# A change to a kernel

A Trainium2 kernel in raw Bass. Each change is traced through the code before it is run; then its result is given, and at the end why.

## The inputs

The reference program's inputs, by name, type and shape:

~~~text
x: float32 [32, 128, 128]
ctx_1024: float32 [32, 128, 128]
L0_attn_ddlerp_w: float32 [128, 128]
L0_attn_mix_r: float32 [128]
L0_attn_mix_k: float32 [128]
L0_attn_mix_v: float32 [128]
L0_attn_mix_g: float32 [128]
L0_attn_mix_w: float32 [128]
L0_attn_r_w: float32 [128, 128]
L0_attn_k_w: float32 [128, 128]
L0_attn_v_w: float32 [128, 128]
L0_attn_g_w: float32 [128, 128]
L0_attn_w_w: float32 [128, 128]
L0_attn_out_w: float32 [128, 128]
L0_attn_gn_weight: float32 [128]
L0_attn_gn_bias: float32 [128]
L0_xattn_wq_w: float32 [128, 1024]
L0_xattn_wq_b: float32 [1024]
L0_xattn_wk_w: float32 [128, 1024]
L0_xattn_wk_b: float32 [1024]
L0_xattn_wv_w: float32 [128, 1024]
L0_xattn_wv_b: float32 [1024]
L0_xattn_mk: float32 [1, 128, 1024]
L0_xattn_mv: float32 [1, 128, 1024]
L0_xattn_wo_w: float32 [1024, 128]
L0_xattn_wo_b: float32 [128]
L0_ffn_router_w: float32 [8, 128]
L0_ffn_w1: float32 [8, 512, 128]
L0_ffn_b1: float32 [8, 512]
L0_ffn_w2: float32 [8, 128, 512]
L0_ffn_b2: float32 [8, 128]
L1_attn_mask: int32 [2, 256]
L1_attn_Wq: float32 [128, 128]
L1_attn_Wk: float32 [128, 128]
L1_attn_Wv: float32 [128, 128]
L1_attn_gq: float32 [8]
L1_attn_bq: float32 [8]
L1_attn_gk: float32 [8]
L1_attn_bk: float32 [8]
L1_attn_Wo: float32 [128, 128]
L1_attn_bo: float32 [128]
L1_xattn_W_proj: float32 [128, 128]
L1_xattn_b_proj: float32 [128]
L1_ffn_weight: float32 [128, 128]
L1_ffn_bias: float32 [128]
L1_ffn_delta_w: float32 [128, 4]
L1_ffn_delta_act: float32 [1]
~~~

## The kernel

This version passes the check below. Parts that the changes do not touch are left out, as marked.

~~~python
from contextlib import ExitStack
import concourse.bass as bass
from concourse import mybir
F32 = mybir.dt.float32
F32R = mybir.dt.float32r
BF16 = mybir.dt.bfloat16
U32 = mybir.dt.uint32
I32 = mybir.dt.int32
ALU = mybir.AluOpType
ACT = mybir.ActivationFunctionType
AX = mybir.AxisListType
D = 128
T = 128
SEQS = 32
GS = 4
GROUPS = SEQS // GS
N = GS * T
H = 16
DH = D // H
# ... lines 20 to 22 left out
E = 8
# ... lines 24 to 33 left out
def bcast(ap, axis, n):
    shape = list(ap.shape)
    shape.insert(axis, n)
    return ap.unsqueeze(axis).to_broadcast(shape)
CAP = SEQS * T + T
TILES = 2 * SEQS * T // T + E - 1
ROWS = E * CAP + (TILES + 2) * T
SLOTS = 16
UNITS = SLOTS * GROUPS
# ... lines 43 to 48 left out
    BLOCKS += [("local", _g), ("self", _g + 2)]
BLOCKS += [("local", GROUPS - 2), ("local", GROUPS - 1)]
# ... lines 51 to 60 stand in the diff
def group_from(starts, slot, offset):
    return starts.index(slot - offset) if slot - offset in starts else None
def uses_of(table, first, last):
    order = {}
    for s in range(first, last):
        for name, offset in table.items():
            g = group_at(s, offset)
# ... lines 68 to 71 left out
SEMS = (
# ... lines 73 to 79 left out
    "c_thin", "c_th", "c_sel", "c_pos", "c_sc",
    "m_tab", "m_zero", "m_zd", "m_w1h", "m_w1l", "in_m0", "in_m1", "in_m2", "in_m3", "in_m4", "in_m5",
# ... lines 82 to 90 stand in the diff
    "h_wo", "h_add",
)
def decoder(nc, d):
    ctx = ExitStack()
    with ctx:
        S = {n: ctx.enter_context(nc.semaphore(n)) for n in SEMS}
# ... lines 97 to 101 left out
        P = ctx.enter_context(nc.psum_tensor("P", [128, 8, 512], F32))
        xs = nc.dram_tensor("scr_xs", (ROWS, D), F32, kind="Internal").ap()
        ys = nc.dram_tensor("scr_ys", (TILES * T, D), F32, kind="Internal").ap()
        xres = nc.dram_tensor("scr_x", (SEQS, T, D), F32, kind="Internal").ap()
        def sb(name, shape, dt=F32):
            return ctx.enter_context(nc.sbuf_tensor(name, shape, dt))
# ... lines 108 to 122 left out
        slot_out = sb("slot_out", [128, 2, SEQS], U32)
        gate_a = sb("gate_a", [128, SEQS])
        gate_b = sb("gate_b", [128, SEQS])
# ... lines 126 to 134 left out
        ri = sb("ri", [128, 3, 8])
        dve_steps = [0]
        st_steps = [0]
        def link(eng, ins):
            dve_steps[0] += 1
            ins.then_inc(S["dve"], 1)
            eng.wait_ge(S["dve"], dve_steps[0])
        def b3(t):
            return t.rearrange("p (b t) -> p b t", b=GS)
# ... lines 144 to 175 left out
        def ln_heads(dve, k, seqs, src, mv_sem):
            before = st_steps[0]
            for b in seqs:
                nc.vector.bn_stats(st[:, k, b, :], src[:, b, :]).then_inc(S["ln_st"], 1)
            st_steps[0] += len(seqs)
            for n, b in enumerate(seqs):
                dve.wait_ge(S["ln_st"], before + n + 1)
                nc.vector.bn_aggr(mvs[:, k, b, :], st[:, k, b, :]).then_inc(S[mv_sem], 1)
        def ln_eps(dve, k, lo, hi, mv_sem, mv_count, ve_sem):
            dve.wait_ge(S[mv_sem], mv_count)
            nc.vector.tensor_scalar(ve[:, k, lo:hi], mvs[:, k, lo:hi, 1], LN_EPS, None, ALU.add).then_inc(S[ve_sem], 1)
# ... lines 187 to 189 left out
        def ln_tails(dve, k, seqs, src, dst, rs_sem, rs_count, done):
            dve.wait_ge(S[rs_sem], rs_count)
            for b in seqs:
# ... lines 193 to 209 stand in the diff
                    eng.dma_start(dst[tuple(slice(None) for _ in dst.shape)], src).then_inc(S[sem], 16)
        def first_phase():
            own = ExitStack()
            def sb1(name, shape, dt=F32):
                return own.enter_context(nc.sbuf_tensor(name, shape, dt))
# ... lines 215 to 252 left out
            hn = sb1("hn", [128, 4, 64])
# ... lines 254 to 264 left out
            gate = sb1("gate", [128, GS, E])
# ... lines 266 to 277 left out
            bank7 = P[:, 7, :]
            def filled(name, g):
                return b7[name, g] + 1
# ... lines 281 to 315 left out
            def sync_program(sp):
                sp.dma_start(x1[:, :, :], d["x"][rows(0)].rearrange("b t c -> t b c")).then_inc(S["in_x1"], 16)
                load(sp, loads_a, "ld_a")
                for s in range(FIRST, LAST):
# ... lines 320 to 325 left out
                    if g is not None:
                        sp.wait_ge(S["b7_read"], filled("r", g))
# ... lines 328 to 331 left out
                    if g is not None:
                        sp.wait_ge(S["b7_read"], filled("v", g))
# ... lines 334 to 336 left out
                    for half, offset in ((0, -29), (1, -27)):
                        g = group_at(s, offset)
                        if g is not None:
                            part = slice(4 * half, 4 * half + 4)
                            sp.wait_ge(S["st_v"], 16 * g + 16)
                            if g:
                                sp.wait_ge(S["a_o"], g)
                                if half:
                                    sp.wait_ge(S["b7"], filled("og", g - 1))
# ... lines 346 to 372 left out
            def pool_program(pool):
                nc.gpsimd.memset(zero[:, :], 0.0)
                for s in range(FIRST, LAST + 16):
# ... lines 376 to 379 left out
                    if g is not None:
                        pool.wait_ge(S["b7_read"], filled("norm", g))
# ... lines 382 to 393 left out
                    for j in range(DH):
                        g = group_at(s, -25 + j)
                        if g is not None:
                            pool.wait_ge(S["b7_read"], filled("k", g))
# ... lines 398 to 419 left out
            def tensor_program(pe):
# ... lines 421 to 434 left out
                for s in range(FIRST, LAST):
                    if s == -23:
                        pe.wait_ge(S["su_dve"], 1)
                        nc.tensor.transpose(P[:, 5, 0:128], wfq, ident[:, :]).then_inc(S["su_pe"], 1)
# ... lines 439 to 543 left out
                    done = max(0, min(i + 1, UNITS))
                    chunk = qk_chunk(s)
                    if chunk:
                        g, c, keys = chunk
                        if done:
                            pe.wait_ge(S["b_pts"], 2 * done - 1)
# ... lines 550 to 556 left out
                        else:
                            pe.wait_ge(S["b7_read"], filled("xt", g))
# ... lines 559 to 725 left out
            def vector_program(dve):
# ... lines 727 to 736 left out
                for s in range(FIRST, LAST):
# ... lines 738 to 831 left out
                    if g is not None:
                        home = xb[:, g % 3, :, :]
# ... lines 834 to 859 left out
                    if g is not None:
# ... lines 861 to 863 left out
                        dve.wait_ge(S["b7_read"], filled("lg", g))
# ... lines 865 to 883 left out
                    if g is not None:
                        here = slice(GS * g, GS * g + GS)
                        dve.wait_ge(S["b7"], filled("cum", g))
# ... lines 887 to 890 left out
                        dve.wait_ge(S["b7_read"], filled("cum", g))
# ... lines 892 to 903 left out
                    if chunk:
# ... lines 905 to 910 left out
                        nc.vector.tensor_tensor(V[:, b, part], P[:, 5, :], bv[:, part], ALU.add).then_inc(S["b_v"], 1)
# ... lines 912 to 939 left out
        def spread_homes():
            def sb_spread(name, shape):
                return ctx.enter_context(nc.sbuf_tensor(name, shape, F32))
# ... lines 943 to 945 left out
        def second_phase(homes):
            own = ExitStack()
            def sb2(name, shape, dt=F32):
                return own.enter_context(nc.sbuf_tensor(name, shape, dt))
# ... lines 950 to 983 left out
            qS, kS, xnE, vD, vE, kTe = homes
# ... lines 985 to 994 left out
            def sync_program(sp):
# ... lines 996 to 1002 left out
                for v in nc.values_load_multi_w_load_instructions(ends[0:1, 0:E + 1], engines=[mybir.EngineType.SP],
                                                                  min_val=0, max_val=ROWS - T,
                                                                  skip_runtime_bounds_check_because=IN_RANGE)[1]:
                    sp.dma_start(xs[bass.ds(v, T), :], zero[:, :]).then_inc(S["m_zd"], 16)
# ... lines 1007 to 1042 left out
            def tensor_program(pe):
                def transposed(t):
# ... lines 1045 to 1047 left out
                    nc.tensor.transpose(P[:, t % 2, 0:128], xt[:, t % LOADS, :], ident[:, :]).then_inc(S["m_xt"], 1)
# ... lines 1049 to 1058 left out
                def turned(t):
# ... lines 1060 to 1092 left out
            def scalar_program(act):
# ... lines 1094 to 1098 left out
                def high(t):
# ... lines 1100 to 1102 left out
                    nc.scalar.copy(xh[:, t % 2, :], P[:, t % 2, 0:128]).then_inc(S["m_xh"], 1)
# ... lines 1104 to 1118 left out
            def vector_program(dve):
# ... lines 1120 to 1166 left out
                e1, e2 = {}, {}
# ... lines 1168 to 1204 left out
        def third_phase(homes):
            own = ExitStack()
            def sb3(name, shape, dt=F32):
                return own.enter_context(nc.sbuf_tensor(name, shape, dt))
            qS, kS, xnE, vD, vE, kTe = homes
            HOMES = 6
            xb = sb3("xh3", [128, HOMES, GS, 128])
            ya = sb3("ya", [128, GS, 128])
            yb = sb3("yb", [128, GS, 128])
            xnD = sb3("xnD", [128, GS, 128])
            xTd = sb3("xTd", [128, N])
            qkv = sb3("qkv", [128, GS, 384])
            qkq = sb3("qkq", [128, GS, 256])
            qTd = sb3("qTd", [128, 2, 4, N])
            kTd = sb3("kTd", [128, 2, 4, N])
# ... lines 1220 to 1226 stand in the diff
            xf = sb3("xf", [128, GS, 128])
            xfT = sb3("xfT", [128, N])
            q3 = [sb3(f"q{k}", [128, GS, 128]) for k in range(3)]
            small = [sb3(f"qs{k}", [128, GS * NB]) for k in range(3)]
            hn = sb3("hn3", [128, 3, 128])
            h7 = {}
            for s in range(FIRST_H, LAST_H):
                for starts, table in ((SELF_AT, BANK7S), (LOCAL_AT, BANK7L)):
                    for name, offset in table.items():
                        g = group_from(starts, s, offset)
                        if g is not None:
                            h7[name, g] = len(h7)
            bank7 = P[:, 7, :]
            scores = P[:, 0:2, :].rearrange("p k (m n) -> p k m n", m=4)
            scoresT = P[:, 2:4, :].rearrange("p k (m n) -> p k m n", m=4)
# ... lines 1242 to 1249 stand in the diff
                return slice(GS * g, GS * g + GS)
            def home(g):
                return xb[:, g % HOMES, :, :]
            def self_at(s, offset):
                return group_from(SELF_AT, s, offset)
            def local_at(s, offset):
                return group_from(LOCAL_AT, s, offset)
            def unit(u):
                kind, g = BLOCKS[u // 8]
                return kind == "local", g, (u % 8) // 2, u % 2
            def pass_of(u):
# ... lines 1261 to 1267 stand in the diff
                        sp.dma_start(home(g), xres[rows(g)].rearrange("b t c -> t b c"))\
                          .then_inc(S[f"in_xh{g % HOMES}"], 16)
                    g = local_at(s, -8)
                    if g is not None:
# ... lines 1272 to 1276 left out
                        for j in range(4):
                            for b in range(GS):
# ... lines 1279 to 1285 stand in the diff
                          .then_inc(S[f"st_o{g % 2}"], 16)
# ... lines 1287 to 1307 stand in the diff
                            nc.gpsimd.affine_select(e[:, :, 0:64], e[:, :, 0:64], [[0, 8], [1, 64]], ALU.is_ge, 0.0,
                                                    base=64, channel_multiplier=-1).then_inc(S["h_sel"], 1)
# ... lines 1310 to 1324 stand in the diff
                            pool.wait_ge(S["h_pv"], SELF_AT[g - 2] + 8)
# ... lines 1326 to 1336 stand in the diff
                                pool.wait_ge(S["h_pv"], LOCAL_AT[g - 1] + 2 * b + 2)
                            nc.gpsimd.tensor_copy(vE[:, b, :, 0:DH],
                                                  ctk[:, g % 2, b, :].rearrange("p (h c) -> p h c", c=DH))\
                              .then_inc(S["e_vm"], 1)
# ... lines 1341 to 1350 stand in the diff
                          .then_inc(S["f_yb"], 1)
            def tensor_program(pe):
                def bank7_free(name, g):
                    if h7[name, g]:
                        pe.wait_ge(S["h7_read"], h7[name, g])
                def transposed(src):
                    for b in range(GS):
                        m = nc.tensor.transpose(bank7[:, b * T:(b + 1) * T], src[:, b, :], ident[:, :])
                    m.then_inc(S["h7"], 1)
# ... lines 1360 to 1376 stand in the diff
                        local, g, b, r = unit(u)
                        q, k = (qTe, kTe[:, g % 2]) if local else (qTd[:, g % 2], kTd[:, g % 2])
# ... lines 1379 to 1388 left out
                    if 0 <= s < UNITS_H:
# ... lines 1390 to 1395 left out
                        if local:
                            pe.wait_ge(S["h7_read"], filled(f"e{b}", g))
                            pe.wait_ge(S[f"in_kt{g % 2}"], 16 * 4 * GS * (g // 2 + 1))
                        else:
                            pe.wait_ge(S["h7_read"], filled(f"qt{2 * r + 1}", g))
                    if 0 <= u < UNITS_H:
                        pe.wait_ge(S["h_q2"], u + 1)
                        if u:
                            pe.wait_ge(S["h_exp"], u)
                    for j in (0, 2):
                        for n in range(2):
# ... lines 1407 to 1411 left out
                            if 0 <= u < UNITS_H:
# ... lines 1413 to 1415 left out
                                    m.then_inc(S["h_st"], 1)
# ... lines 1417 to 1428 stand in the diff
                            pe.wait_ge(S["d_vm"], g + 1)
                        v = vE if local else vD[:, g % 2]
# ... lines 1431 to 1437 stand in the diff
                    if 0 <= u < UNITS_H:
                        local, g, b, r = unit(u)
# ... lines 1440 to 1460 stand in the diff
                    g = self_at(s, BANK7S["dxt"])
                    if g is not None:
                        bank7_free("dxt", g)
                        pe.wait_ge(S["d_xn"], GS * g + GS)
                        transposed(xnD)
                    for b in range(GS):
                        g = self_at(s, BANK7S[f"qkv{b}"])
                        if g is not None:
                            bank7_free(f"qkv{b}", g)
                            nc.tensor.matmul(bank7[:, 0:384], xTd[:, b * T:(b + 1) * T], wD[:, :], start=True,
                                             stop=True).then_inc(S["h7"], 1)
                    for a in range(4):
                        g = self_at(s, BANK7S[f"kt{a}"])
                        if g is not None:
                            bank7_free(f"kt{a}", g)
                            pe.wait_ge(S["d_qkn"], 2 * g + 2)
# ... lines 1477 to 1481 left out
                    for b in range(GS):
                        g = local_at(s, BANK7L[f"e{b}"])
                        if g is not None:
# ... lines 1485 to 1490 left out
                            m.then_inc(S["h7"], 1)
                    g = local_at(s, BANK7L["ft"])
                    if g is not None:
                        bank7_free("ft", g)
                        pe.wait_ge(S["f_xq"], g + 1)
                        transposed(xf)
                    g = local_at(s, BANK7L["fmm"])
                    if g is not None:
                        bank7_free("fmm", g)
                        for b in range(GS):
                            m = nc.tensor.matmul(bank7[:, b * T:(b + 1) * T], xfT[:, b * T:(b + 1) * T], wqT[:, :],
                                                 start=True, stop=True)
                        m.then_inc(S["h7"], 1)
            def scalar_program(act):
                def got(name, g):
# ... lines 1506 to 1512 stand in the diff
                        if n >= 2:
                            act.wait_ge(S["h_wo"], n - 1)
                        nc.scalar.copy(oTh[:, n % 2, :], oT_bank).then_inc(S["h_oth"], 1)
# ... lines 1516 to 1524 stand in the diff
                        if u >= 2:
                            act.wait_ge(S["h_st"], u - 1)
                        dst = qm[:, u % 2, :, :].rearrange("p t q -> p (t q)")
                        if unit(u)[0]:
                            nc.scalar.activation(dst, qm_bank, ACT.Copy, scale=gbs[:, 7:8]).then_inc(S["h_q2"], 1)
# ... lines 1530 to 1536 stand in the diff
                            act.wait_ge(S["h_back"], u - 1)
                        nc.scalar.copy(ot[:, u % 2, :, :].rearrange("p t q -> p (t q)"), pv_bank)\
                          .then_inc(S["h_ot"], 1)
                    g = self_at(s, BANK7S["dxt"])
                    if g is not None:
                        got("dxt", g)
                        nc.scalar.copy(xTd[:, :], bank7).then_inc(S["h7_read"], 1)
                    for b in range(GS):
                        g = self_at(s, BANK7S[f"qkv{b}"])
                        if g is not None:
                            got(f"qkv{b}", g)
                            if g and b == 0:
# ... lines 1549 to 1557 stand in the diff
                        if g is not None:
                            got(f"kt{a}", g)
                            if g >= 2:
                                act.wait_ge(S["h_st"], SELF_AT[g - 2] + 8)
                            nc.scalar.activation(kTd[:, g % 2, a, :], bank7, ACT.Identity, bias=gbs[:, 5:6],
                                                 scale=gbs[:, 2:3]).then_inc(S["h7_read"], 1)
                        g = self_at(s, BANK7S[f"qt{a}"])
                        if g is not None:
                            got(f"qt{a}", g)
                            if g >= 2:
                                act.wait_ge(S["h_s"], SELF_AT[g - 2] + 8)
                            nc.scalar.activation(qTd[:, g % 2, a, :], bank7, ACT.Identity, bias=gbs[:, 1:2],
                                                 scale=gbs[:, 0:1]).then_inc(S["h7_read"], 1)
                    for b in range(GS):
                        g = local_at(s, BANK7L[f"e{b}"])
                        if g is not None:
# ... lines 1574 to 1576 left out
                            nc.scalar.activation(qTe[:, :, b * T:(b + 1) * T],
                                                 bank7.rearrange("p (a n) -> p a n", a=4), ACT.Copy,
                                                 scale=gbs[:, 6:7]).then_inc(S["h7_read"], 1)
                    g = local_at(s, BANK7L["ft"])
                    if g is not None:
                        got("ft", g)
                        nc.scalar.copy(xfT[:, :], bank7).then_inc(S["h7_read"], 1)
            def vector_program(dve):
                quant = quantise_parts(dve, xf, xf, GS, sfac[:, 4:5], q3, small)
                nc.vector.tensor_tensor(gbs[:, 4:5], gbs[:, 0:1], mask4[:, 1:2], ALU.add)
# ... lines 1587 to 1594 stand in the diff
                        dve.wait_ge(S["h_wo"], n + 1)
                        if local:
                            dve.wait_ge(S["e_xb"], GS * g + b + 1)
                        else:
                            dve.wait_ge(S["d_xb"], g + 1)
                        nc.vector.tensor_tensor(home(g)[:, b, :], home(g)[:, b, :], wo_bank, ALU.add)\
                          .then_inc(S["h_add"], 1)
                        dve.wait_ge(S["h_add"], n + 1)
                    if 0 <= s < UNITS_H:
                        local, g, b, r = unit(s)
                        dve.wait_ge(S["h_s"], s + 1)
# ... lines 1606 to 1617 stand in the diff
                                dve.wait_ge(S["h_t"], LOCAL_AT[g - 1] + 2 * b + 2)
                            nc.vector.tensor_scalar(xnE[:, b, :, 0:DH],
                                                    home(g)[:, b, :].rearrange("p (h c) -> p h c", c=DH),
                                                    mvs[:, 1, b, 0:1], rstd[:, 1, b:b + 1], ALU.subtract, ALU.mult)\
                              .then_inc(S["e_xn"], 1)
# ... lines 1623 to 1703 stand in the diff
                    sync_program(sp)
# ... lines 1705 to 1769 left out
~~~

## The check

Each version is built for the chip and then run in the instruction-level simulator with its race detector on. The run must end, and the outputs must be finite and agree with the reference within bounds. A version can fail by a data race, a semaphore race, a deadlock, NaN or inf, wrong values, a read of memory that it has not written, or a refusal by the build. The simulator fills memory that was never written with NaN and refuses most reads of bytes that still belong to an earlier tile. The race detector takes semaphore waits and drains, with what follows from them, as order. Queue order serves between TensorE's matmuls and transposes, except in the row-tile case below; on another engine it does not order a compute instruction's write after an earlier compute instruction's read, whatever the distance. It also counts as data races, when nothing orders them, two engines on one PSUM bank and 32-partition quadrant, reads included; two matmuls from different row tiles of one tiling mode into one bank and quadrant; and two Pool instructions in which different Q7 cores both read or both write the same 16 partitions, the cores being counted from each operand's start partition. A wait on an engine's compute instruction covers its earlier compute instructions. Most reads of SBUF or PSUM bytes last written under another tensor's name are refused, padding included.

## Change 1, to the kernel above

~~~diff
--- before.py
+++ after.py
@@ -51,10 +51,10 @@
 SELF_AT = [8 * BLOCKS.index(("self", _g)) for _g in range(GROUPS)]
 LOCAL_AT = [8 * BLOCKS.index(("local", _g)) for _g in range(GROUPS)]
 UNITS_H = 8 * len(BLOCKS)
-BANK7S = {"dxt": -21, "qkv0": -19, "qkv1": -17, "qkv2": -15, "qkv3": -13, "kt0": -8, "qt0": -7, "kt1": -6, "qt1": -5,
+BANK7S = {"dxt": -22, "qkv0": -21, "qkv1": -20, "qkv2": -19, "qkv3": -18, "kt0": -8, "qt0": -7, "kt1": -6, "qt1": -5,
           "kt2": -4, "qt2": -3, "kt3": -2, "qt3": -1}
-BANK7L = {"e0": -4, "e1": -2, "e2": 0, "e3": 2, "ft": 22, "fmm": 23}
-FIRST_H, LAST_H = -36, UNITS_H + 18
+BANK7L = {"e0": -4, "e1": -2, "e2": 0, "e3": 2, "ft": 23, "fmm": 24}
+FIRST_H, LAST_H = -42, UNITS_H + 19
 def group_at(slot, offset):
     g, r = divmod(slot - offset, SLOTS)
     return g if r == 0 and 0 <= g < GROUPS else None
@@ -82,9 +82,9 @@
     "st_m0", "st_m1", "st_m2", "st_m3",
     "m_xt", "m_xh", "m_xl", "m_up", "m_hb", "m_hg", "m_tr", "m_ht", "m_dn", "m_y",
     "m_pad", "in_g",
-    "h7", "h7_read", "in_xh0", "in_xh1", "in_xh2", "in_xh3", "in_xh4", "in_xh5", "in_ya", "in_ctk0", "in_ctk1",
+    "h7", "h7_read", "in_xh0", "in_xh1", "in_xh2", "in_xh3", "in_xh4", "in_xh5", "in_ya0", "in_ya1", "in_ya2", "in_ya3", "in_ctk0", "in_ctk1",
     "in_kt0", "in_kt1", "st_o0", "st_o1",
-    "d_cmb", "d_mv", "d_ve", "d_rs", "d_xn", "d_xb", "d_sq", "d_qkn", "d_vm", "su_g",
+    "d_cmb", "d_mv", "d_ve", "d_rs", "d_xn", "d_xb", "d_sq", "d_inv", "d_qkn", "d_vm", "su_g",
     "e_mv", "e_ve", "e_rs", "e_xn", "e_xb", "e_vm",
     "f_mv", "f_ve", "f_rs", "f_xn", "f_yb", "f_xq",
     "h_s", "h_half", "h_max", "h_t", "h_q2", "h_st", "h_exp", "h_sel", "h_pv", "h_ot", "h_back", "h_on", "h_tr", "h_oth",
@@ -193,17 +193,24 @@
                 nc.vector.tensor_scalar(dst[:, b, :], src[:, b, :], mvs[:, k, b, 0:1], rstd[:, k, b:b + 1],
                                         ALU.subtract, ALU.mult).then_inc(S[done], 1)
         ALL = range(GS)
-        def inv_sqrt(dve, v, y, t):
+        def inv_sqrt_guess(dve, v, y, t):
             link(dve, nc.vector.tensor_scalar(t.bitcast(I32), v.bitcast(I32), 1, None,
                                               ALU.arith_shift_right))
             link(dve, nc.vector.tensor_scalar(y.bitcast(I32), t.bitcast(I32), -1.0, float(0x5F3759DF),
                                               ALU.mult, ALU.add))
+        def inv_sqrt_step(dve, v, y, t, done=None):
+            link(dve, nc.vector.scalar_tensor_tensor(out=t, in0=y, scalar=-0.5, in1=y,
+                                                     op0=ALU.mult, op1=ALU.mult))
+            link(dve, nc.vector.tensor_tensor(t, t, v, ALU.mult))
+            m = nc.vector.scalar_tensor_tensor(out=y, in0=t, scalar=1.5, in1=y, op0=ALU.add, op1=ALU.mult)
+            if done:
+                m.then_inc(S[done], 1)
+            else:
+                link(dve, m)
+        def inv_sqrt(dve, v, y, t):
+            inv_sqrt_guess(dve, v, y, t)
             for _ in range(3):
-                link(dve, nc.vector.scalar_tensor_tensor(out=t, in0=y, scalar=-0.5, in1=y,
-                                                         op0=ALU.mult, op1=ALU.mult))
-                link(dve, nc.vector.tensor_tensor(t, t, v, ALU.mult))
-                link(dve, nc.vector.scalar_tensor_tensor(out=y, in0=t, scalar=1.5, in1=y,
-                                                         op0=ALU.add, op1=ALU.mult))
+                inv_sqrt_step(dve, v, y, t)
         def load(eng, loads, sem):
             with nc.allow_non_contiguous_dma(reason="weights, once"):
                 for dst, src in loads:
@@ -1220,7 +1227,7 @@
             qTe = sb3("qTe", [128, 4, N])
             ctk = sb3("ctk", [128, 2, GS, 128])
             qm = sb3("qm", [128, 2, 2, T])
-            et = sb3("et", [128, 3, 2, 4, T])
+            et = sb3("et", [128, 4, 2, 4, T])
             ot = sb3("ot", [128, 2, 2, T])
             on3 = sb3("on3", [128, 2, 128])
             oTh = sb3("oTh", [128, 2, 128])
@@ -1242,8 +1249,8 @@
             qm_bank = P[:, 4, 0:2 * T]
             oT_bank = P[:, 4, 2 * T:3 * T]
             pv_bank = P[:, 5, 0:2 * T]
+            wo_bank = P[:, 5, 2 * T:3 * T]
             turned = P[:, 6, 0:2 * T]
-            wo_bank = P[:, 6, 2 * T:3 * T]
             def filled(name, g):
                 return h7[name, g] + 1
             def rows(g):
@@ -1261,7 +1268,7 @@
                 return u // 2
             def sync_program(sp):
                 for s in range(FIRST_H, LAST_H):
-                    g = self_at(s, -36)
+                    g = self_at(s, -42)
                     if g is not None:
                         if g >= HOMES:
                             sp.wait_ge(S[f"st_o{g % 2}"], 16 * ((g - HOMES) // 2 + 1))
@@ -1279,7 +1286,7 @@
                                 sp.dma_start(kTe[32 * j:32 * j + DH, g % 2, :, b * T:(b + 1) * T],
                                              d["ctxT"][GS * g + b].rearrange("(a j r) t -> j r a t", a=4, j=4)[j])\
                                   .then_inc(S[f"in_kt{g % 2}"], 16)
-                    g = local_at(s, 24)
+                    g = local_at(s, 26)
                     if g is not None:
                         sp.wait_ge(S["h7_read"], filled("fmm", g))
                         sp.dma_start(d["out"][rows(g)].rearrange("b t c -> t b c"), home(g))\
@@ -1287,21 +1294,13 @@
                 for k in range(2):
                     sp.wait_ge(S[f"st_o{k}"], 16 * (GROUPS // 2))
             def pool_program(pool):
+                v, y = hn[:, 0, :], hn[:, 1, :]
+                y3 = y.rearrange("p (b g) -> p b g", b=GS)
                 for s in range(FIRST_H, LAST_H):
-                    for k in range(4):
-                        g = self_at(s, -32 + k)
-                        if g is not None:
-                            if g:
-                                pool.wait_ge(S["d_cmb"], 2 * GS * g)
-                            at = GS * g + k
-                            for h, y in enumerate((ya, yb)):
-                                pool.indirect_dma_start(y[:, k, :], None, ys,
-                                                        bass.IndirectOffsetOnAxis(slot_out[:, h, at:at + 1], 0))\
-                                    .then_inc(S["in_ya"], 16)
                     u = s - 2
                     if 0 <= u < UNITS_H:
                         pool.wait_ge(S["h_exp"], u + 1)
-                        e = et[:, u % 3, :, :, :].rearrange("p k m q -> p (k m) q")
+                        e = et[:, u % 4, :, :, :].rearrange("p k m q -> p (k m) q")
                         if unit(u)[0]:
                             nc.gpsimd.affine_select(e[:, :, 64:T], e[:, :, 64:T], [[0, 8], [-1, 64]], ALU.is_ge, 0.0,
                                                     base=0, channel_multiplier=1)
@@ -1310,15 +1309,37 @@
                         else:
                             nc.gpsimd.affine_select(e, e, [[0, 8], [1, T]], ALU.is_ge, 0.0, base=0,
                                                     channel_multiplier=-1).then_inc(S["h_sel"], 1)
-                    g = self_at(s, -23)
+                    for k in range(2 * GS):
+                        g = self_at(s, -38 + k)
+                        if g is not None:
+                            b, h = divmod(k, 2)
+                            at = GS * g + b
+                            if g:
+                                pool.wait_ge(S["d_cmb"], 2 * (at - GS) + 2)
+                            pool.indirect_dma_start((ya, yb)[h][:, b, :], None, ys,
+                                                    bass.IndirectOffsetOnAxis(slot_out[:, h, at:at + 1], 0))\
+                                .then_inc(S[f"in_ya{b}"], 16)
+                    for b in range(GS):
+                        g = self_at(s, -31 + b)
+                        if g is not None:
+                            at = GS * g + b
+                            pool.wait_ge(S[f"in_ya{b}"], 32 * (g + 1))
+                            pool.wait_ge(S[f"in_xh{g % HOMES}"], 16 * (g // HOMES + 1))
+                            for k, (t, gate) in enumerate(((ya, gate_a), (yb, gate_b))):
+                                nc.gpsimd.scalar_tensor_tensor(
+                                    out=home(g)[:, b, :], in0=t[:, b, :], scalar=gate[:, at:at + 1],
+                                    in1=home(g)[:, b, :], op0=ALU.mult, op1=ALU.add).then_inc(S["d_cmb"], 1)
+                                if k == 0:
+                                    pool.wait_ge(S["d_cmb"], 2 * at + 1)
+                    g = self_at(s, -24)
                     if g is not None:
                         ln_pow(pool, 0, 0, GS, "d_ve", g + 1, "d_rs")
-                    g = self_at(s, -21)
+                    g = self_at(s, -17)
                     if g is not None:
                         pool.wait_ge(S["d_xn"], GS * g + GS)
                         nc.gpsimd.tensor_tensor(home(g), home(g), bcast(bias4[:, 1, :], 1, GS), ALU.add)\
                           .then_inc(S["d_xb"], 1)
-                    g = self_at(s, -12)
+                    g = self_at(s, -16)
                     if g is not None:
                         pool.wait_ge(S["h7_read"], filled("qkv3", g))
                         if g >= 2:
@@ -1326,11 +1347,27 @@
                         nc.gpsimd.tensor_copy(vD[:, g % 2, :, :, 0:DH],
                                               qkv[:, :, 256:384].rearrange("p b (h c) -> p b h c", c=DH))\
                           .then_inc(S["d_vm"], 1)
+                    for k, offset in ((1, -11), (0, -9)):
+                        g = self_at(s, offset)
+                        if g is not None:
+                            pool.wait_ge(S["d_inv"], g + 1)
+                            if k:
+                                dst = kS[:, :, :, 0:DH]
+                                if g:
+                                    pool.wait_ge(S["h7"], filled("kt3", g - 1))
+                            else:
+                                dst = qS[:, g % 2, :, :, 0:DH]
+                                if g >= 2:
+                                    pool.wait_ge(S["h_t"], SELF_AT[g - 2] + 8)
+                            nc.gpsimd.tensor_tensor(dst, qkv[:, :, k * 128:(k + 1) * 128]
+                                                    .rearrange("p b (h c) -> p b h c", c=DH),
+                                                    bcast(y3[:, :, k * H:(k + 1) * H], 3, DH), ALU.mult)\
+                              .then_inc(S["d_qkn"], 1)
                     for b in range(GS):
-                        g = local_at(s, -7 + 2 * b)
+                        g = local_at(s, -6 + 2 * b)
                         if g is not None:
                             ln_pow(pool, 1, b, b + 1, "e_ve", GS * g + b + 1, "e_rs")
-                        g = local_at(s, -3 + 2 * b)
+                        g = local_at(s, -2 + 2 * b)
                         if g is not None:
                             pool.wait_ge(S[f"in_ctk{g % 2}"], 16 * (g // 2 + 1))
                             if g:
@@ -1341,10 +1378,10 @@
                             pool.wait_ge(S["e_xn"], GS * g + b + 1)
                             nc.gpsimd.tensor_tensor(home(g)[:, b, :], home(g)[:, b, :], bias4[:, 2, :], ALU.add)\
                               .then_inc(S["e_xb"], 1)
-                    g = local_at(s, 16)
+                    g = local_at(s, 17)
                     if g is not None:
                         ln_pow(pool, 2, 0, GS, "f_ve", g + 1, "f_rs")
-                    g = local_at(s, 17)
+                    g = local_at(s, 21)
                     if g is not None:
                         pool.wait_ge(S["f_xn"], GS * g + GS)
                         nc.gpsimd.tensor_tensor(home(g), home(g), bcast(bias4[:, 3, :], 1, GS), ALU.add)\
@@ -1360,17 +1397,17 @@
                 def quads(t, a):
                     return t[:, :, 4 * a:4 * a + 4, :].rearrange("p b j r -> p b (j r)")
                 for s in range(FIRST_H, LAST_H):
-                    u = s - 5
+                    u = s - 7
                     if 0 <= u < UNITS_H and u % 2:
                         n = pass_of(u)
                         pe.wait_ge(S["h_on"], u + 1)
                         pe.wait_ge(S["h_q2"], min(s - 1, UNITS_H))
                         nc.tensor.transpose(oT_bank, on3[:, n % 2, :], ident[:, :]).then_inc(S["h_tr"], 1)
-                    u = s - 6
+                    u = s - 8
                     if 0 <= u < UNITS_H and u % 2:
                         n = pass_of(u)
                         pe.wait_ge(S["h_oth"], n + 1)
-                        pe.wait_ge(S["h_on"], min(s - 4, UNITS_H))
+                        pe.wait_ge(S["h_ot"], min(s - 4, UNITS_H))
                         nc.tensor.matmul(wo_bank, oTh[:, n % 2, :], (wE if unit(u)[0] else wDo)[:, :], start=True,
                                          stop=True).then_inc(S["h_wo"], 1)
                     def score(u, n, j):
@@ -1417,12 +1454,14 @@
                         if j == 0 and 0 <= s < UNITS_H + 2:
                             m.then_inc(S["h_half"], 1)
                             pe.wait_ge(S["h_half"], s + 1)
-                    u = s - 3
+                    u = s - 4
                     if 0 <= u < UNITS_H:
                         local, g, b, r = unit(u)
                         pe.wait_ge(S["h_sel"], u + 1)
                         if u:
                             pe.wait_ge(S["h_ot"], u)
+                        if u >= 5:
+                            pe.wait_ge(S["h_add"], (u - 3) // 2)
                         if local:
                             pe.wait_ge(S["e_vm"], GS * g + b + 1)
                         else:
@@ -1431,7 +1470,7 @@
                         for t in range(2):
                             for j in range(4):
                                 m = nc.tensor.matmul(pv_bank[32 * j:32 * j + 32, t * T:(t + 1) * T],
-                                                     v[:, b, 8 * r + 4 * t + j, :], et[:, u % 3, j % 2, 2 * t + j // 2, :],
+                                                     v[:, b, 8 * r + 4 * t + j, :], et[:, u % 4, j % 2, 2 * t + j // 2, :],
                                                      start=True, stop=True)
                         m.then_inc(S["h_pv"], 1)
                     u = s - 1
@@ -1440,21 +1479,19 @@
                         pe.wait_ge(S["h_max"], u + 1)
                         if u:
                             pe.wait_ge(S["h_q2"], u)
-                        if u >= 5:
-                            pe.wait_ge(S["h_oth"], (u - 3) // 2)
+                        if u >= 7:
+                            pe.wait_ge(S["h_oth"], (u - 5) // 2)
                         src = xnE if local else qS[:, g % 2]
                         for t in range(2):
                             a = 2 * r + t
                             m = nc.tensor.transpose(qm_bank[:, t * T:(t + 1) * T],
                                                     src[:, b, 4 * a:4 * a + 4, :].rearrange("p j r -> p (j r)"), ident[:, :])
                         m.then_inc(S["h_t"], 1)
-                    u = s - 4
+                    u = s - 5
                     if 0 <= u < UNITS_H:
                         pe.wait_ge(S["h_ot"], u + 1)
                         if u:
                             pe.wait_ge(S["h_on"], u)
-                        if u >= 3:
-                            pe.wait_ge(S["h_add"], (u - 1) // 2)
                         for t in range(2):
                             m = nc.tensor.transpose(turned[:, t * T:(t + 1) * T], ot[:, u % 2, t, :], ident[:, :])
                         m.then_inc(S["h_back"], 1)
@@ -1506,7 +1543,7 @@
                     act.wait_ge(S["h7"], filled(name, g))
                 act.wait_ge(S["su_g"], 1)
                 for s in range(FIRST_H, LAST_H):
-                    u = s - 5
+                    u = s - 7
                     if 0 <= u < UNITS_H and u % 2:
                         n = pass_of(u)
                         act.wait_ge(S["h_tr"], n + 1)
@@ -1516,9 +1553,9 @@
                     u = s - 2
                     if 0 <= u < UNITS_H:
                         act.wait_ge(S["h_st"], u + 1)
-                        if u >= 3:
-                            act.wait_ge(S["h_pv"], u - 2)
-                        nc.scalar.activation(et[:, u % 3, :, :, :], scoresT, ACT.Exp).then_inc(S["h_exp"], 1)
+                        if u >= 4:
+                            act.wait_ge(S["h_pv"], u - 3)
+                        nc.scalar.activation(et[:, u % 4, :, :, :], scoresT, ACT.Exp).then_inc(S["h_exp"], 1)
                     u = s - 1
                     if 0 <= u < UNITS_H:
                         act.wait_ge(S["h_t"], u + 1)
@@ -1530,7 +1567,7 @@
                         else:
                             nc.scalar.activation(dst, qm_bank, ACT.Identity, bias=gbs[:, 1:2], scale=gbs[:, 4:5])\
                               .then_inc(S["h_q2"], 1)
-                    u = s - 3
+                    u = s - 4
                     if 0 <= u < UNITS_H:
                         act.wait_ge(S["h_pv"], u + 1)
                         if u >= 2:
@@ -1549,9 +1586,11 @@
                                 act.wait_ge(S["d_qkn"], 2 * g)
                                 act.wait_ge(S["d_vm"], g)
                             nc.scalar.copy(qkv[:, b, :], bank7[:, 0:384]).then_inc(S["h7_read"], 1)
-                    g = self_at(s, -12)
+                    g = self_at(s, -17)
                     if g is not None:
                         act.wait_ge(S["h7_read"], filled("qkv3", g))
+                        if g:
+                            act.wait_ge(S["d_inv"], g)
                         nc.scalar.activation(qkq[:, :, :], qkv[:, :, 0:256], ACT.Square).then_inc(S["d_sq"], 1)
                     for a in range(4):
                         g = self_at(s, BANK7S[f"kt{a}"])
@@ -1587,8 +1626,21 @@
                 nc.vector.tensor_tensor(gbs[:, 5:6], gbs[:, 3:4], mask4[:, 1:2], ALU.add)
                 link(dve, nc.vector.tensor_scalar(gbs[:, 6:7], mask4[:, 0:1], DH ** -0.5, None, ALU.mult))
                 nc.vector.tensor_tensor(gbs[:, 7:8], gbs[:, 6:7], mask4[:, 1:2], ALU.add).then_inc(S["su_g"], 1)
+                v, y, t = hn[:, 0, :], hn[:, 1, :], hn[:, 2, :]
+                v3 = v.rearrange("p (b g) -> p b g", b=GS)
                 for s in range(FIRST_H, LAST_H):
                     u = s - 6
+                    if 0 <= u < UNITS_H:
+                        n = pass_of(u)
+                        dve.wait_ge(S["h_back"], u + 1)
+                        if u % 2 == 0 and n >= 2:
+                            dve.wait_ge(S["h_tr"], n - 1)
+                        heads = turned.rearrange("p (h c) -> p h c", c=32)
+                        link(dve, nc.vector.reciprocal(ri[:, u % 3, :], heads[:, :, DH]))
+                        nc.vector.tensor_tensor(on3[:, n % 2, 64 * (u % 2):64 * (u % 2) + 64]
+                                                .rearrange("p (h c) -> p h c", c=DH), heads[:, :, 0:DH],
+                                                bcast(ri[:, u % 3, :], 2, DH), ALU.mult).then_inc(S["h_on"], 1)
+                    u = s - 8
                     if 0 <= u < UNITS_H and u % 2:
                         local, g, b, r = unit(u)
                         n = pass_of(u)
@@ -1606,12 +1658,32 @@
                         q = xnE if local else qS[:, g % 2]
                         nc.vector.tensor_reduce(q[:, b, 8 * r:8 * r + 8, DH].rearrange("p (m k) -> p k m", k=2), scores,
                                                 AX.X, ALU.max, negate=True).then_inc(S["h_max"], 1)
+                    g = local_at(s, 17)
+                    if g is not None:
+                        ln_eps(dve, 2, 0, GS, "f_mv", GS * g + GS, "f_ve")
+                    g = local_at(s, 18)
+                    if g is not None:
+                        if g:
+                            dve.wait_ge(S["h7"], filled("ft", g - 1))
+                        ln_tails(dve, 2, ALL, home(g), xf, "f_rs", g + 1, "f_xn")
+                        dve.wait_ge(S["f_xn"], GS * g + GS)
+                    for k in range(4):
+                        g = local_at(s, 19 + k)
+                        if g is not None:
+                            m = quant[k]()
+                            if k == 3:
+                                m.then_inc(S["f_xq"], 1)
+                    g = local_at(s, 25)
+                    if g is not None:
+                        dve.wait_ge(S["f_yb"], g + 1)
+                        dve.wait_ge(S["h7"], filled("fmm", g))
+                        nc.vector.tensor_tensor(home(g), home(g), b3(bank7), ALU.add).then_inc(S["h7_read"], 1)
                     for b in range(GS):
-                        g = local_at(s, -7 + 2 * b)
+                        g = local_at(s, -6 + 2 * b)
                         if g is not None:
                             ln_heads(dve, 1, [b], home(g), "e_mv")
                             ln_eps(dve, 1, b, b + 1, "e_mv", GS * g + b + 1, "e_ve")
-                        g = local_at(s, -6 + 2 * b)
+                        g = local_at(s, -5 + 2 * b)
                         if g is not None:
                             dve.wait_ge(S["e_rs"], GS * g + b + 1)
                             if g:
@@ -1623,81 +1695,35 @@
                         g = local_at(s, 10 + 2 * b)
                         if g is not None:
                             ln_heads(dve, 2, [b], home(g), "f_mv")
-                    for k, offset in ((0, -25), (1, -24)):
+                    for k, offset in ((0, -27), (1, -25)):
                         g = self_at(s, offset)
                         if g is not None:
-                            if k == 0:
-                                dve.wait_ge(S["in_ya"], 16 * 2 * GS * (g + 1))
-                                dve.wait_ge(S[f"in_xh{g % HOMES}"], 16 * (g // HOMES + 1))
-                            for b in (2 * k, 2 * k + 1):
-                                for y, gate in ((ya, gate_a), (yb, gate_b)):
-                                    nc.vector.scalar_tensor_tensor(
-                                        out=home(g)[:, b, :], in0=y[:, b, :], scalar=gate[:, GS * g + b:GS * g + b + 1],
-                                        in1=home(g)[:, b, :], op0=ALU.mult, op1=ALU.add).then_inc(S["d_cmb"], 1)
-                                    if y is ya:
-                                        dve.wait_ge(S["d_cmb"], 2 * GS * g + 2 * b + 1)
-                            if k == 1:
-                                dve.wait_ge(S["d_cmb"], 2 * GS * (g + 1))
+                            dve.wait_ge(S["d_cmb"], 2 * (GS * g + 2 * k + 2))
+                            ln_heads(dve, 0, [2 * k, 2 * k + 1], home(g), "d_mv")
+                            if k:
+                                ln_eps(dve, 0, 0, GS, "d_mv", GS * g + GS, "d_ve")
                     g = self_at(s, -23)
-                    if g is not None:
-                        ln_heads(dve, 0, ALL, home(g), "d_mv")
-                        ln_eps(dve, 0, 0, GS, "d_mv", GS * g + GS, "d_ve")
-                    g = self_at(s, -22)
                     if g is not None:
                         if g:
                             dve.wait_ge(S["h7"], filled("dxt", g - 1))
                         ln_tails(dve, 0, ALL, home(g), xnD, "d_rs", g + 1, "d_xn")
-                    v, y, t = hn[:, 0, :], hn[:, 1, :], hn[:, 2, :]
-                    v3, y3 = [a.rearrange("p (b g) -> p b g", b=GS) for a in (v, y)]
-                    g = self_at(s, -11)
+                    g = self_at(s, -16)
                     if g is not None:
                         dve.wait_ge(S["d_sq"], g + 1)
                         link(dve, nc.vector.tensor_reduce(v3, qkq[:, :, :].rearrange("p b (g c) -> p b g c", c=DH), AX.X, ALU.add))
                         link(dve, nc.vector.tensor_scalar(v, v, 1.0 / DH, LN_EPS, ALU.mult, ALU.add))
-                    g = self_at(s, -10)
-                    if g is not None:
-                        inv_sqrt(dve, v, y, t)
-                    g = self_at(s, -9)
+                    g = self_at(s, -15)
                     if g is not None:
                         if g:
-                            dve.wait_ge(S["h7"], filled("kt3", g - 1))
-                        for k, dst in ((1, kS[:, :, :, 0:DH]), (0, qS[:, g % 2, :, :, 0:DH])):
-                            heads = qkv[:, :, k * 128:(k + 1) * 128].rearrange("p b (h c) -> p b h c", c=DH)
-                            if k == 0 and g >= 2:
-                                dve.wait_ge(S["h_t"], SELF_AT[g - 2] + 8)
-                            nc.vector.tensor_tensor(dst, heads, bcast(y3[:, :, k * H:(k + 1) * H], 3, DH), ALU.mult)\
-                              .then_inc(S["d_qkn"], 1)
-                    g = local_at(s, 16)
-                    if g is not None:
-                        ln_eps(dve, 2, 0, GS, "f_mv", GS * g + GS, "f_ve")
-                    g = local_at(s, 17)
-                    if g is not None:
-                        if g:
-                            dve.wait_ge(S["h7"], filled("ft", g - 1))
-                        ln_tails(dve, 2, ALL, home(g), xf, "f_rs", g + 1, "f_xn")
-                        dve.wait_ge(S["f_xn"], GS * g + GS)
-                    for k in range(4):
-                        g = local_at(s, 18 + k)
-                        if g is not None:
-                            m = quant[k]()
-                            if k == 3:
-                                m.then_inc(S["f_xq"], 1)
-                    g = local_at(s, 23)
-                    if g is not None:
-                        dve.wait_ge(S["f_yb"], g + 1)
-                        dve.wait_ge(S["h7"], filled("fmm", g))
-                        nc.vector.tensor_tensor(home(g), home(g), b3(bank7), ALU.add).then_inc(S["h7_read"], 1)
-                    u = s - 4
-                    if 0 <= u < UNITS_H:
-                        n = pass_of(u)
-                        dve.wait_ge(S["h_back"], u + 1)
-                        if u % 2 == 0 and n >= 2:
-                            dve.wait_ge(S["h_tr"], n - 1)
-                        heads = turned.rearrange("p (h c) -> p h c", c=32)
-                        link(dve, nc.vector.reciprocal(ri[:, u % 3, :], heads[:, :, DH]))
-                        nc.vector.tensor_tensor(on3[:, n % 2, 64 * (u % 2):64 * (u % 2) + 64]
-                                                .rearrange("p (h c) -> p h c", c=DH), heads[:, :, 0:DH],
-                                                bcast(ri[:, u % 3, :], 2, DH), ALU.mult).then_inc(S["h_on"], 1)
+                            dve.wait_ge(S["d_qkn"], 2 * g)
+                        inv_sqrt_guess(dve, v, y, t)
+                        inv_sqrt_step(dve, v, y, t)
+                    g = self_at(s, -14)
+                    if g is not None:
+                        inv_sqrt_step(dve, v, y, t)
+                    g = self_at(s, -13)
+                    if g is not None:
+                        inv_sqrt_step(dve, v, y, t, "d_inv")
             with nc.Block() as block:
                 @block.sync
                 def _(sp):
~~~

### Trace

**Step 1. Hunks in order.**
- Tables: BANK7S moves dxt to -22 and qkv0..3 to -21..-18. BANK7L moves ft/fmm to 23/24. The range becomes -42 .. UNITS_H+19.
- SEMS: `in_ya` splits into in_ya0..3, and `d_inv` is new.
- `inv_sqrt` splits into a guess and steps, with an optional `done`.
- `et` goes from 3 to 4 buffers. `wo_bank` moves from PSUM bank 6 to bank 5, columns 256:384.
- SP: the home load moves to -42 and the store to +26.
- Pool: gathers at -38+k, and the combine moves from Vector to Pool at -31+b. ln_pow goes to -24, the bias add to -17 and the vD copy from -12 to -16. The q/k scaling moves to Pool at -11/-9. The local and f stages shift.
- PE: oT transpose s-7, wo s-8, pv s-4, turned s-5, with changed waits.
- ACT: oTh copy s-7, exp ring 4, ot copy s-4, Square at -17 with a `d_inv` wait.
- DVE: on3 at s-6, add at s-8, f and d stages reordered, combine removed.

**Step 2. Slots.** The loop appends `("local", _g), ("self", _g + 2)`, so self 0 and self 1 come before it and the order is self0, self1, local0, self2, local1, and so on. The initial line is left out, but the loop starts "self" at 2 and the last line adds local 6 and 7, which leaves two self blocks in front. SELF_AT = 0, 8, 24, 40, 56, 72, 88, 104; LOCAL_AT = 16, 32, 48, ..., 96, 112, 120; UNITS_H = 128. LAST_H is 147, and the last store is at 120+26 = 146, inside the range. The first load is at -42, also inside.

**Step 3. Home ring.** Home 6 loads in slot 88-42 = 46 and waits on store 0, issued in slot 16+26 = 42. Home 7 loads in 62; store 1 is in 58. Both stores precede the waits on SP, so this closes.

**Step 4. Gathers and combine.** Can a gather for g=1 wait on a combine later in Pool's own stream? Gather k=0 is in slot -30 and needs `d_cmb` >= 2; combine b=0 of g=0 is in slot -31 and gives 2. Gather k=2 is in slot -29 and needs 4; combine b=1 is in slot -30. In slot -31 gather k=7 stands before combine b=0, which needs in_ya0 = 32 from k=0 and k=1 and the home load's in_xh0 = 16. Each in_ya semaphore gets two DMAs, and the wait takes the full 32, as the Trainium skill's DMA page requires (only the full increment means landed). The second combine reads home after `d_cmb` 2*at+1. This closes. Vector's heads at -27/-25 wait for 8g+4 and 8g+8, which cover two and four sequences.

**Step 5. qkv buffer.** ACT writes qkv0 of g=1 in slot 8-21 = -13 and waits `d_qkn` >= 2. Pool supplies that for g=0 in slots -11 and -9. Could this be a cycle? Pool up to slot -9 needs `d_inv` 1 (DVE slot -13), `d_sq` 1 (ACT slot -17) and `d_xn` 8 (DVE slot -15), the last for the g=1 bias in slot -9. DVE slot -15 needs `h7` of dxt 0 and Pool's ln_pow in slot -16. None needs ACT past slot -13, so ACT stalls and then continues. For g=1, Pool's k=1 in slot -3 waits on kt3 of g=0 from PE slot -2, which needs no later Pool work. It closes.

**Step 6. PSUM bank 5.** pv writes and wo share bank 5. wo waits `h_ot` >= s-4: in slot s the last earlier pv is unit s-5, and its ot copy makes `h_ot` s-4. pv of unit u waits `h_add` (u-3)//2. For u=5 in slot 9, this asks 1: wo of unit 1 is in slot 9 and stands before pv in the PE loop, and its add is in DVE slot 9. The DVE add comes after on3 of unit 3, whose `h_back` comes from PE slot 8. No cycle here.

**Step 7. et ring.** exp of unit u in buffer u%4 waits `h_pv` >= u-3, which covers unit u-4. exp u is in slot u+2 and pv u-4 is in slot u. This closes.

**Step 8. The vD copy, first trips.** The Pool lines are:
`g = self_at(s, -16)`, `pool.wait_ge(S["h7_read"], filled("qkv3", g))`, `if g >= 2:` `pool.wait_ge(S["h_pv"], SELF_AT[g - 2] + 8)`.
- g=0 (slot -16) and g=1 (slot -8) skip the last wait.
- g=2: slot 24-16 = 8, and the wait is `h_pv` >= 0+8 = 8.

Does anything reach 8 while Pool stands in slot 8? `h_pv` rises only at the end of pv, once per unit (`m.then_inc(S["h_pv"], 1)`), so 8 means unit 7's pv is done. That pv runs in PE slot 11 under `pe.wait_ge(S["h_sel"], u + 1)`, which is `h_sel` >= 8.

`h_sel` is raised only by Pool's affine_select, at `u = s - 2`, once per unit. By slot 8 Pool has issued units 0..6, since unit 6's select stands above the vD copy in the same slot. `h_sel` is therefore 7. Unit 7's select is in Pool slot 9, behind the blocked wait.

**Step 9. Is there a way out of the cycle?** Pool's instruction stream passes a wait only when it is met. Pool slot 8 waits for `h_pv` 8, pv 7 waits for `h_sel` 8, and `h_sel` 8 stands in Pool slot 9. No other line raises either semaphore. In the earlier version the copy was in slot 24-12 = 12, after unit 7's select in slot 9, with pv 7 in PE slot 10; that offset had the room. The new one is four slots earlier while pv is also a slot later. The cycle is independent of timing.

**Step 10. Other groups.** g=3: slot 24, needs `h_pv` 16, unit 15's select in Pool slot 17: fine. g=4: slot 40, needs 32, select of unit 31 in slot 33: fine. Only g=2 closes the cycle, because self 0 and self 2 are 24 slots apart and the later pairs 32.

**Step 11. Remaining places.** qS for g=2 on Pool in slot 15 waits `h_t` 8, and unit 7's transpose is in PE slot 8: fine by itself. xnE for local 7 waits `h_t` 114+2b in DVE slot 115+2b, with the transpose in PE slot 114+2b. vE for local 7 waits `h_pv` 114+2b in Pool slot 118+2b, with pv in PE slot 117+2b and its select in Pool slot 115+2b. f heads at L+10+2b follow the add in slot L+2b+9. `e` heads of local 0 in slot 10+2b follow the self add in slot 9+2b. The fmm add moves to +25 and its fill to +24, before the scores it could block. Growth of `et` is 4 KiB per partition; the full total cannot be formed. The Trainium skill does not say whether scalar_tensor_tensor is accepted on GpSimd, which leaves a small chance of a build refusal.

**Step 12. Weighing.** The fault of steps 8 and 9 is certain on every schedule: Pool stops in slot 8 of the third phase, then PE stops at the pv that needs `h_sel` 8, and ACT and Vector starve behind it. No race met earlier was found. The forecast is a deadlock.

Verdict before the run: it deadlocks (chance of passing: 3 in 100).

### Result

The version was refused by the build.

~~~text
ValueError: I-20318: Engine Pool is invalid for TensorScalarPtr instruction. Must be DVE. A scalar_tensor_tensor runs only on the Vector engine (DVE), and the compiler refuses the program. Use nc.vector.scalar_tensor_tensor
  line 1751, in decoder: third_phase(homes)
  line 1731, in third_phase: @block.gpsimd
  line 1733, in _: pool_program(pool)
  line 1329, in pool_program: nc.gpsimd.scalar_tensor_tensor(
~~~

## Trying a fix

Line 1329 is the scalar_tensor_tensor of the expert combine, which the change moved from nc.vector to nc.gpsimd. It lowers to TensorScalarPtr, and the build accepts that only on DVE. Step 11 named this as a small risk. The move can stay if Pool uses tensor_tensor, which it already runs with a bcast operand: one product in place in ya or yb, then one add into home. A sequence then raises d_cmb four times, so the gather's wait and Vector's wait need new counts, and each add must wait for its product. No other printed nc.gpsimd line uses scalar_tensor_tensor. The deadlock of steps 8 and 9 would show next: the vD copy at -16 waits for h_pv 8 ahead of unit 7's select. Its offset returns to -12.

~~~diff
--- before.py
+++ after.py
@@ -1316,5 +1316,5 @@
                             at = GS * g + b
                             if g:
-                                pool.wait_ge(S["d_cmb"], 2 * (at - GS) + 2)
+                                pool.wait_ge(S["d_cmb"], 4 * (at - GS) + 4)
                             pool.indirect_dma_start((ya, yb)[h][:, b, :], None, ys,
                                                     bass.IndirectOffsetOnAxis(slot_out[:, h, at:at + 1], 0))\
@@ -1327,9 +1327,10 @@
                             pool.wait_ge(S[f"in_xh{g % HOMES}"], 16 * (g // HOMES + 1))
                             for k, (t, gate) in enumerate(((ya, gate_a), (yb, gate_b))):
-                                nc.gpsimd.scalar_tensor_tensor(
-                                    out=home(g)[:, b, :], in0=t[:, b, :], scalar=gate[:, at:at + 1],
-                                    in1=home(g)[:, b, :], op0=ALU.mult, op1=ALU.add).then_inc(S["d_cmb"], 1)
-                                if k == 0:
-                                    pool.wait_ge(S["d_cmb"], 2 * at + 1)
+                                part = t[:, b:b + 1, :]
+                                nc.gpsimd.tensor_tensor(part, part, bcast(gate[:, at:at + 1], 2, 128), ALU.mult)\
+                                  .then_inc(S["d_cmb"], 1)
+                                pool.wait_ge(S["d_cmb"], 4 * at + 2 * k + 1)
+                                nc.gpsimd.tensor_tensor(home(g)[:, b:b + 1, :], home(g)[:, b:b + 1, :], part, ALU.add)\
+                                  .then_inc(S["d_cmb"], 1)
                     g = self_at(s, -24)
                     if g is not None:
@@ -1340,5 +1341,5 @@
                         nc.gpsimd.tensor_tensor(home(g), home(g), bcast(bias4[:, 1, :], 1, GS), ALU.add)\
                           .then_inc(S["d_xb"], 1)
-                    g = self_at(s, -16)
+                    g = self_at(s, -12)
                     if g is not None:
                         pool.wait_ge(S["h7_read"], filled("qkv3", g))
@@ -1699,5 +1700,5 @@
                         g = self_at(s, offset)
                         if g is not None:
-                            dve.wait_ge(S["d_cmb"], 2 * (GS * g + 2 * k + 2))
+                            dve.wait_ge(S["d_cmb"], 4 * (GS * g + 2 * k + 2))
                             ln_heads(dve, 0, [2 * k, 2 * k + 1], home(g), "d_mv")
                             if k:
~~~

Only tensor_tensor remains in the combine. The wait for 4 * at + 3 follows the second product and so covers the first add, which orders the second add's read of home. The last count per sequence is 4 * at + 4. The vD copy of g=2 stands in Pool slot 12, after unit 7's select in slot 9. Risks are left-out lines, a race among the shifted stages, and the build's view of the broadcast gate. Chance of passing: 77 in 100.

The patched version failed with a data race.

~~~text
PsumBankConflict: PSUM bank conflict (core 0): PE WRITE(P) and the earlier DVE READ(P) both use PSUM bank 5, partitions 0-31, and nothing orders them: the earlier instruction is DVE instruction #2851 and engine PE is only synchronized with DVE instructions through #2850. Two engines may not access one 2048-byte PSUM bank within the same 32-partition quadrant at the same time, reads included and whether or not their bytes overlap (here partitions 0-127 on DVE and 0-127 on PE): the bank is one single-ported RAM per partition and the hardware does not arbitrate. On trn2 the NEFF runs to completion and NRT reports TRAINIUM_NC_ERROR_TYPE_PSUM_COLLISION (NRT_EXEC_COMPLETED_WITH_ERR, code 1004), a colliding read can return corrupted data and a colliding Activation or DVE write is mostly dropped; measured for every pairing of a PE write, an Activation read or write and a DVE read or write in one block, clean across quadrants and across banks. Order the two with a semaphore wait, or put them on different banks. (neuron-cc's scheduler fences such pairs, in a pass concourse does not run; Tile s
~~~

### A second try, on top of the first

The first try's causes were right: the build accepts the kernel and no deadlock shows. A race that they hid remains; the message is cut at its end. The change moved wo_bank into bank 5, where only pv waits for h_add. pv ends with unit 127 in PE slot 131, with a wait for h_add 62. The output products still to come are n=62 in slot 133 and n=63 in slot 135. Before n=63, PE has waited for h_on 128, the on3 of unit 127 in DVE slot 133, which fits #2850. The add of n=62, next in that slot, fits #2851, and no wait covers it. The product must itself wait for h_add n. Bank 4 has no such gap: each product waits for h_oth n+1 before the next oT transpose.

~~~diff
--- before.py
+++ after.py
@@ -1409,4 +1409,6 @@
                         n = pass_of(u)
                         pe.wait_ge(S["h_oth"], n + 1)
+                        if n:
+                            pe.wait_ge(S["h_add"], n)
                         pe.wait_ge(S["h_ot"], min(s - 4, UNITS_H))
                         nc.tensor.matmul(wo_bank, oTh[:, n % 2, :], (wE if unit(u)[0] else wDo)[:, :], start=True,
~~~

Add n-1 stands in DVE slot 2n+7 and product n in PE slot 2n+9. Up to n=62 a pv between the products already asked for at least this count, so only n=63 gains a new order. DVE slot 133 needs nothing from PE slot 135 or later, so no cycle forms. What remains is the drain of local 6 and 7 in slots 135 to 146, whose waits for h7, f_xn and f_yb look complete, and the output comparison. Chance of passing: 87 in 100.

The patched version passed the check.

The run confirms that Pool takes the `tensor_tensor` combine and that the wait for `h_add` n clears the bank 5 race. It tested neither the vD copy's return to -12 nor the `4 *` counts alone, and no run showed the deadlock. The patch cures the faults; the added wait orders something new only at n=63. The copy's earlier slot is given up, and the combine stays on Pool. The patched version was not run on a chip.

## Why change 1 failed

The deciding rule is one of operations, not of order: a `scalar_tensor_tensor` exists only on the Vector engine, and the build refuses it elsewhere before slots, semaphores or values count. The rule comes from the message. In the passing kernel the combine was issued as `nc.vector.scalar_tensor_tensor`, which is what protected it.

The second fault has another rule: two engines may not use one PSUM bank and quadrant unordered, reads included, even at disjoint columns. Before the change, `wo_bank` lay in bank 6 beside `turned`, and the transpose of unit 127 into `turned` waited for `h_add` 63 ahead of the last product. The change removed that wait, and the one it gave to pv asks for only 62 at unit 127.

On a chip. The build refuses this version, so no program exists and nothing reaches a chip.

The trace in hindsight. Step 4 went wrong: it closed the combine on semaphore order and never tested `nc.gpsimd.scalar_tensor_tensor` against its engine. It also miscounted a slot: gather k=2 of g=1 is in slot 8-38+2 = -28, not -29, which leaves its order after combine b=1 in slot -30 unchanged. Step 12's forecast of a deadlock named the wrong failure, since the build refused the kernel before any wait could run. Step 11 noticed the question and left it as "a small chance of a build refusal". The removed Vector combine beside the new `nc.gpsimd` call showed the engine change.

The deadlock of steps 8 and 9 recounts correctly but was never run, since the first try already moved the copy; the patched version has it in slot 12.

Step 6 was incomplete. It tested the pv wait on its first trip and not the drain, where pass 63's `wo` in slot 135 has no pv between it and the add of pass 62. The first try's run showed that race.

To carry over. When a compute instruction is moved to another engine, check first that this engine has that operation, before tracing its waits; `scalar_tensor_tensor` is refused on Pool.
